# A change to a kernel

A Trainium2 kernel in Tile. Each change is traced through the code before it is run; then its result is given, and at the end why.

## The inputs

From the reference program:

~~~python
kernel_name = 'mk_adaln_d1_jaxref_r4_99c1df'
~~~

The reference program's inputs, by name, type and shape:

~~~text
L0_attn_u: float32 [16, 1024, 256]
L0_attn_log_A: float32 [256]
L0_attn_W_B: float32 [256, 256]
L0_attn_b_B: float32 [256]
L0_attn_W_C: float32 [256, 256]
L0_attn_b_C: float32 [256]
L0_attn_W_D: float32 [256, 256]
L0_attn_b_D: float32 [256]
L0_attn_log_dt: float32 [1]
L0_ffn_W_fc: float32 [1024, 256]
L0_ffn_W_proj: float32 [256, 1024]
L0_c: float32 [16, 256]
L0_wmod: float32 [256, 1536]
~~~

## The kernel

This version passes the check below.

~~~python
from contextlib import ExitStack
import numpy as np
import concourse.bass as bass
import concourse.tile as tile
from concourse import mybir
from concourse._compat import with_exitstack
from concourse.masks import make_identity
F32 = mybir.dt.float32
F32R = mybir.dt.float32r
AF = mybir.ActivationFunctionType
ALU = mybir.AluOpType
PSUM = bass.MemoryType.PSUM
P = 128
D = 256
KD = D // P
FF = 1024
KF = FF // P
NB = 16
T = 1024
TT = 512
SUB = TT // P
TILES = NB * T // TT
EPS = 1e-5
HIDB = 4
OB = 4
BETA, THRESHOLD, STEPS = 0.9, 1.0, 5
def spikes(y):
    one, mem, count = np.float32(THRESHOLD), np.float32(0), 0
    for _ in range(STEPS):
        reset = np.float32(mem - one > 0)
        mem = np.float32(np.float32(np.float32(BETA) * mem) + y) - reset * one
        count += int(mem - one > 0)
    return count
def spike_levels():
    levels = []
    for k in range(1, STEPS + 1):
        lo, hi = 0, int(np.float32(4.0).view(np.int32))
        while hi - lo > 1:
            mid = (lo + hi) // 2
            if spikes(np.int32(mid).view(np.float32)) < k:
                lo = mid
            else:
                hi = mid
        levels.append(float(np.int32(lo).view(np.float32)))
    return levels
class InOrder:
    def __init__(self, tc, engine):
        self.tc, self.engine = tc, engine
    def __getattr__(self, name):
        issue = getattr(self.engine, name)
        def issue_in_order(*args, **kwargs):
            return self.tc.keep_in_program_order(issue(*args, **kwargs))
        return issue_in_order
@with_exitstack
def adaln_kernel(ctx: ExitStack, tc: tile.TileContext, x, xq, w_bT, w_cT, w_dT, w_fcT, w_projT, cols,
                 wmod, out):
    nc = tc.nc
    V, S, PE, G, Q = (InOrder(tc, e) for e in (nc.vector, nc.scalar, nc.tensor, nc.gpsimd, nc.sync))
    levels = spike_levels()
    const = ctx.enter_context(tc.tile_pool(name="const", bufs=1))
    dram = ctx.enter_context(tc.tile_pool(name="dram", bufs=1, space=bass.MemoryType.DRAM))
    io = ctx.enter_context(tc.tile_pool(name="io", bufs=2))
    work = ctx.enter_context(tc.tile_pool(name="work", bufs=2))
    small = ctx.enter_context(tc.tile_pool(name="small", bufs=4))
    ps_f = ctx.enter_context(tc.tile_pool(name="ps_f", bufs=4, space=PSUM))
    ps_y = ctx.enter_context(tc.tile_pool(name="ps_y", bufs=2, space=PSUM))
    ps_p = ctx.enter_context(tc.tile_pool(name="ps_p", bufs=2, space=PSUM))
    def split(hi, lo, src, E=V):
        S.activation(hi, src, AF.Copy)
        E.tensor_tensor(lo, src, hi.bitcast(F32), ALU.subtract)
    xts, xqs = {}, {}
    def load(t):
        if t >= TILES:
            return
        xts[t] = io.tile([P, KD, TT], F32, tag="x", name=f"x_{t}", bufs=2)
        Q.dma_start(out=xts[t], in_=x[t])
    def load_q(t):
        if t >= TILES:
            return
        xqs[t] = io.tile([P, SUB, D], F32, tag="xq", name=f"xq_{t}", bufs=2)
        Q.dma_start(out=xqs[t], in_=xq[t])
    col = const.tile([P, KD * NB + 4 * KD + 1], F32, name="col")
    Q.dma_start(out=col, in_=cols)
    xqs[0] = io.tile([P, SUB, D], F32, tag="xq", name="xq_0", bufs=2)
    for s in (slice(0, 2), slice(2, 4)):
        Q.dma_start(out=xqs[0][:, s], in_=xq[0][:, s])
    cs = col[:, 0:KD * NB].rearrange("p (k b) -> p k b", k=KD)
    la, bb, bc, bd = (col[:, KD * (NB + n):KD * (NB + n + 1)] for n in range(4))
    ldt = col[:, KD * (NB + 4):]
    wm1 = work.tile([P, KD, 3 * D], F32, tag="hid", name="wm1", bufs=HIDB)
    wm2 = work.tile([P, KD, 3 * D], F32, tag="hid", name="wm2", bufs=HIDB)
    wm_v = wmod.rearrange("(k p) n -> p k n", p=P)
    Q.dma_start(out=wm1[:, :, D:2 * D], in_=wm_v[:, :, D:2 * D])
    fb, fcm, fd = (work.tile([P, KD, D], F32, tag="relu", name=n, bufs=3) for n in ("fb", "fc", "fd"))
    Q.dma_start(out=fb, in_=w_bT.rearrange("(k p) n -> p k n", p=P))
    Q.dma_start(out=wm1[:, :, 0:D], in_=wm_v[:, :, 0:D])
    Q.dma_start(out=fd, in_=w_dT.rearrange("(k p) n -> p k n", p=P))
    Q.dma_start(out=wm1[:, :, 2 * D:], in_=wm_v[:, :, 2 * D:3 * D])
    Q.dma_start(out=fcm, in_=w_cT.rearrange("(k p) n -> p k n", p=P))
    load_q(1)
    load(0)
    Q.dma_start(out=wm2, in_=wm_v[:, :, 3 * D:])
    ff = work.tile([P, KD, FF], F32, tag="hid", name="ff", bufs=HIDB)
    Q.dma_start(out=ff, in_=w_fcT.rearrange("(k p) n -> p k n", p=P))
    load_q(2)
    load(1)
    fp = work.tile([P, KF, D], F32, tag="hid", name="fp", bufs=HIDB)
    Q.dma_start(out=fp, in_=w_projT.rearrange("(k p) n -> p k n", p=P))
    load_q(3)
    ident = const.tile([P, P], F32, name="ident")
    make_identity(nc, ident)
    wb = const.tile([P, 2, KD, D], F32R, name="wb")
    wc = const.tile([P, 2, KD, D], F32R, name="wc")
    wd = const.tile([P, 2, KD, D], F32R, name="wd")
    wf = const.tile([P, 2, KD, FF], F32R, name="wf")
    wp = const.tile([P, 2, KF, D], F32R, name="wp")
    bias_b = const.tile([P, KD, NB], F32, name="bias_b")
    bias_f = const.tile([P, KF, NB], F32, name="bias_f")
    s1 = const.tile([P, KD, NB], F32, name="s1")
    s2 = const.tile([P, KD, NB], F32, name="s2")
    sa = const.tile([P, KD, NB], F32, name="sa")
    sb = const.tile([P, KD, NB], F32, name="sb")
    ga = const.tile([P, KD, NB], F32, name="ga")
    gac = const.tile([P, KD, NB], F32, name="gac")
    gb = const.tile([P, KD, NB], F32, name="gb")
    sil = const.tile([P, KD, NB], F32, name="sil")
    edt = const.tile([P, 1], F32, name="edt")
    ea = const.tile([P, KD], F32, name="ea")
    z = const.tile([P, KD], F32, name="z")
    abar = const.tile([P, KD], F32, name="abar")
    def silu_c():
        S.activation(sil, cs, AF.Exp, scale=-1.0)
        S.activation(edt, ldt, AF.Exp)
        S.activation(ea, la, AF.Exp)
        V.tensor_scalar(sil, sil, 1.0, None, ALU.add)
        V.reciprocal(sil, sil)
        V.tensor_tensor(sil, sil, cs, ALU.mult)
    def decay_steps():
        yield V.tensor_scalar(z, ea, edt, -1.0, ALU.mult, ALU.mult)
        yield V.tensor_scalar(z, z, -104.0, 1.0 / 256, ALU.max, ALU.mult)
        factor, r = 1.0, z
        for n in range(9, 1, -1):
            factor *= n
            yield V.scalar_tensor_tensor(abar, r, factor, z, ALU.add, ALU.mult)
            r = abar
        yield V.tensor_scalar(abar, abar, 1.0 / factor, None, ALU.mult)
        for _ in range(8):
            yield V.scalar_tensor_tensor(abar, abar, 2.0, abar, ALU.add, ALU.mult)
        yield V.tensor_scalar(abar, abar, 1.0, None, ALU.add)
    steps = decay_steps()
    def decay(n):
        for _ in range(n):
            next(steps, None)
    def columns(wm, which, name):
        ps = ps_f.tile([P, KD, NB], F32, tag="ps_f", name=f"ps_{name}")
        for m in range(KD):
            at = which * D + m * P
            for k in range(KD):
                PE.matmul(ps[:, m], lhsT=wm[:, k, at:at + P], rhs=sil[:, k], start=k == 0, stop=k == KD - 1)
        return ps
    def clipped(ps, dst, up, factor):
        S.activation(up, ps, AF.Abs)
        V.tensor_scalar(up, up, 0.25, factor, ALU.max, ALU.mult)
        V.tensor_scalar(dst, ps, 0.0, 2.0, ALU.is_ge, ALU.mult)
        V.scalar_tensor_tensor(dst, dst, -1.0, up, ALU.add, ALU.mult)
    PASSES = ((0, 0), (1, 0), (0, 1))
    def products(ps, w, v, first, last, stationary_w, passes=PASSES, shared=False):
        for n, (i, j) in enumerate(passes):
            for k in range(2):
                a, c = w(i, k), v(j, k)
                PE.matmul(ps, lhsT=a if stationary_w else c, rhs=c if stationary_w else a,
                          start=first and n == 0 and k == 0, stop=last and n == len(passes) - 1 and k == 1,
                          skip_group_check=shared)
    norms = {}
    eps = const.tile([P, 1], F32, name="eps")
    V.memset(eps, EPS)
    class Norm:
        pass
    def blocks_of(x):
        return lambda s: x[:, s]
    def moments(key, src, between=lambda: None, blocks=range(SUB)):
        if key not in norms:
            n = norms[key] = Norm()
            n.sts = [small.tile([P, 6], F32, tag=f"st{s}{key[0]}", name=f"st_{key}_{s}", bufs=2)
                     for s in range(SUB)]
        for s in blocks:
            V.bn_stats(norms[key].sts[s], src(s))
            between()
    def aggregate(key):
        n = norms[key]
        n.mv = small.tile([P, SUB, 2], F32, tag="mv", name=f"mv_{key}")
        for s in range(SUB):
            V.bn_aggr(n.mv[:, s], n.sts[s])
    def root_in(key, E):
        n = norms[key]
        n.v = small.tile([P, SUB], F32, tag="v", name=f"v_{key}")
        n.m = small.tile([P, SUB], F32, tag="m", name=f"m_{key}")
        E.tensor_scalar(n.v, n.mv[:, :, 1], EPS, 1.0, ALU.add, ALU.mult)
        E.tensor_scalar(n.m, n.mv[:, :, 0], -1.0, 1.0, ALU.mult, ALU.mult)
    def root(key):
        n = norms[key]
        n.q = small.tile([P, SUB], F32, tag="q", name=f"q_{key}")
        if hasattr(n, "v"):
            S.activation(n.q, n.v, AF.Sqrt)
        else:
            S.activation(n.q, n.mv[:, :, 1], AF.Sqrt, bias=eps)
    def root_inverse(key):
        q = norms[key].q
        V.reciprocal(q, q)
    def newton(key, E, between=lambda: None):
        n = norms[key]
        n.e = small.tile([P, SUB], F32, tag="e", name=f"e_{key}")
        n.r = small.tile([P, SUB], F32, tag="r", name=f"r_{key}")
        E.tensor_tensor(n.e, n.q, n.q, ALU.mult)
        between()
        E.tensor_tensor(n.e, n.e, n.v, ALU.mult)
        between()
        E.tensor_scalar(n.e, n.e, -0.5, 1.5, ALU.mult, ALU.add)
        between()
        E.tensor_tensor(n.r, n.q, n.e, ALU.mult)
        between()
        E.tensor_tensor(n.m, n.m, n.r, ALU.mult)
    def newton_v(key, between=lambda: None):
        n = norms[key]
        n.e, n.r, n.m = (small.tile([P, SUB], F32, tag=tag, name=f"{tag}_{key}") for tag in "erm")
        V.reciprocal(n.q, n.q)
        between()
        V.scalar_tensor_tensor(n.e, n.q, -0.5, n.q, ALU.mult, ALU.mult)
        between()
        V.scalar_tensor_tensor(n.e, n.mv[:, :, 1], EPS, n.e, ALU.add, ALU.mult)
        between()
        V.scalar_tensor_tensor(n.r, n.e, 1.5, n.q, ALU.add, ALU.mult)
        between()
        V.scalar_tensor_tensor(n.m, n.mv[:, :, 0], -1.0, n.r, ALU.mult, ALU.mult)
    def normalise(key, src):
        n = norms.pop(key)
        xn = work.tile([P, SUB, D], F32, tag="xn", name=f"xn_{key}", bufs=3)
        for s in range(SUB):
            dst, at = xn[:, s], src(s)
            if len(at.shape) == 3:
                dst = dst.rearrange("p (m f r) -> p f m r", m=KD, r=32)
                at = at.rearrange("p f (m r) -> p f m r", m=KD)
            S.activation(dst, at, AF.Identity, bias=n.m[:, s:s + 1], scale=n.r[:, s:s + 1])
        xns[key] = xn
    def normalise_by(key, src, engines):
        n = norms.pop(key)
        xn = work.tile([P, SUB, D], F32, tag="xn", name=f"xn_{key}", bufs=3)
        for s, E in enumerate(engines):
            if E is S:
                S.activation(xn[:, s], src(s), AF.Identity, bias=n.m[:, s:s + 1], scale=n.r[:, s:s + 1])
            else:
                E.tensor_scalar(xn[:, s], src(s), n.r[:, s:s + 1], n.m[:, s:s + 1], ALU.mult, ALU.add)
        xns[key] = xn
    def hop(key):
        w = work.tile([P, D // 32, SUB, 32], F32, tag="xn", name=f"w_{key}", bufs=3)
        V.transpose(w.rearrange("p j s u -> p s j u"),
                    xns.pop(key).rearrange("p s (j r) -> p s j r", r=32))
        d = dram.tile([D, TT], F32, tag=f"hop_{key[0]}", name=f"hop_{key}", bufs=2)
        dv = d.rearrange("(j r) (q c) -> q r j c", r=32, q=P // 32)
        for q in range(P // 32):
            Q.dma_start(out=dv[q], in_=w[32 * q:32 * q + 32].rearrange("r j s u -> r j (s u)"))
        v = work.tile([P, KD, TT], F32, tag="turned", name=f"v_{key}", bufs=3)
        Q.dma_start(out=v, in_=d.rearrange("(k p) t -> p k t", p=P))
        vs[key] = v
    def hop_back(t):
        w = work.tile([P, P // 32, SUB, KD, 32], F32, tag="xn", name=f"w_x{t}", bufs=3)
        V.transpose(w.rearrange("p q s m r -> p m (q s) r"),
                    x1s[t].rearrange("p m (j u) -> p m j u", u=32))
        d = dram.tile([P, SUB * D], F32, tag="hop_x", name=f"hop_x{t}", bufs=2)
        dv = d.rearrange("(q u) (f c) -> f u q c", u=32, f=P // 32)
        for f in range(P // 32):
            Q.dma_start(out=dv[f], in_=w[32 * f:32 * f + 32].rearrange("u q s m r -> u q (s m r)"))
        v = work.tile([P, P // 32, SUB, KD * 32], F32, tag="xm", name=f"xm_{t}", bufs=1)
        Q.dma_start(out=v.rearrange("p f s c -> p (f s c)"), in_=d)
        xms[t] = lambda s: v[:, :, s]
    def scale_of(key):
        t = int(key[1:])
        return (s1 if key[0] == "a" else s2)[:, :, t // 2:t // 2 + 1]
    def scaled_hi(key, src):
        hs[key] = work.tile([P, 2, KD, TT], F32R, tag="h", name=f"h_{key}", bufs=3)
        scale = scale_of(key)
        for k in range(KD):
            S.activation(hs[key][:, 0, k], src(k), AF.Identity, scale=scale[:, k])
    def scaled_lo(key, src):
        h, scale = hs[key], scale_of(key)
        for k in range(KD):
            V.scalar_tensor_tensor(h[:, 1, k], src(k), scale[:, k], h[:, 0, k].bitcast(F32),
                                   ALU.mult, ALU.subtract)
    def turned_hi(key):
        scaled_hi(key, lambda k: vs[key][:, k])
    def turned_lo(key):
        scaled_lo(key, lambda k: vs[key][:, k])
        vs.pop(key)
    pts = {}
    def transpose(key, pool=ps_f, tag="ps_f"):
        xn = xns.pop(key)
        for k in range(KD):
            ps = pts[key, k] = pool.tile([P, TT], F32, tag=tag, name=f"pt_{key}_{k}")
            for s in range(SUB):
                dst = ps[:, s * P:(s + 1) * P]
                if key[0] == "a":
                    dst = ps.rearrange("p (q s u) -> p s q u", s=SUB, u=32)[:, s]
                PE.transpose(dst, xn[:, s, k * P:(k + 1) * P], ident)
    def transpose_back(t, pool, tag):
        pm = [pool.tile([P, 2, D], F32, tag=tag, name=f"pm_{t}_{g}") for g in range(2)]
        for m in range(KD):
            for s in range(SUB):
                PE.transpose(pm[s // 2][:, s % 2, m * P:(m + 1) * P], x1s[t][:, m, s * P:(s + 1) * P], ident)
        xms[t] = lambda s: pm[s // 2][:, s % 2]
    ys, vs, xns, hs, xss, xsps, x1s, xms, relus, hids, accs, outs = ({} for _ in range(12))
    pbs = {}
    def state_input(t):
        h = hs[f"a{t}"]
        for m in range(KD):
            ps = pbs[t, m] = ps_f.tile([P, TT], F32, tag="ps_f", name=f"pb_{t}_{m}")
            products(ps, lambda i, k: wb[:, i, k, m * P:(m + 1) * P], lambda j, k: h[:, j, k], True, True, True)
    bus = {}
    def state_bias(t, blocks=range(KD)):
        b = t // 2
        for m in blocks:
            bu = bus[t, m] = work.tile([P, TT], F32, tag="bu", name=f"bu_{t}_{m}")
            S.activation(bu, pbs.pop((t, m)), AF.Identity, bias=bias_b[:, m, b:b + 1])
    def state_scan(t, blocks=range(KD)):
        if t not in xss:
            xss[t] = work.tile([P, KD, TT], F32, tag="xs", name=f"xs_{t}")
        for m in blocks:
            V.tensor_tensor_scan(xss[t][:, m], abar[:, m:m + 1].to_broadcast([P, TT]), bus.pop((t, m)),
                                 xss[t - 1][:, m, TT - 1:TT] if t % 2 else 0.0, ALU.mult, ALU.add)
    def state_hi(t, blocks=slice(0, KD)):
        if t not in xsps:
            xsps[t] = work.tile([P, 2, KD, TT], F32R, tag="xsp", name=f"xsp_{t}", bufs=1)
        S.activation(xsps[t][:, 0, blocks], xss[t][:, blocks], AF.Copy)
    def state_lo(t, blocks=slice(0, KD)):
        V.tensor_tensor(xsps[t][:, 1, blocks], xss[t][:, blocks], xsps[t][:, 0, blocks].bitcast(F32),
                        ALU.subtract)
    def mix_part(t, w, v, first, last):
        for passes in (PASSES[:2], PASSES[2:]):
            for m in range(KD):
                products(ys[t, m], lambda i, k: w[:, i, k, m * P:(m + 1) * P], lambda j, k: v[:, j, k],
                         first and passes[0] == PASSES[0], last and passes[0] != PASSES[0], True, passes, True)
    def mix_h(t):
        for m in range(KD):
            ys[t, m] = ps_y.tile([P, TT], F32, tag="ps_y", name=f"py_{t}_{m}")
        mix_part(t, wd, hs[f"a{t}"], True, False)
    def mix_xs(t):
        mix_part(t, wc, xsps[t], False, True)
    def x1_tile(t):
        x1s[t] = work.tile([P, KD, TT], F32, tag="x1", name=f"x1_{t}", bufs=4)
        return x1s[t]
    def mix_out_late(t):
        b, x1 = t // 2, x1_tile(t)
        for m in range(KD):
            S.activation(x1[:, m], ys.pop((t, m)), AF.Identity, bias=gac[:, m, b:b + 1], scale=ga[:, m, b:b + 1])
        for m in range(KD):
            V.tensor_tensor(x1[:, m], x1[:, m], xts[t][:, m], ALU.add)
    def residual(t, E=G):
        b = t // 2
        for m in range(KD):
            if E is S:
                S.activation(xts[t][:, m], xts[t][:, m], AF.Identity, bias=gac[:, m, b:b + 1])
            else:
                G.tensor_scalar(xts[t][:, m], xts[t][:, m], gac[:, m, b:b + 1], None, ALU.add)
    def mix_out(t):
        b, x1 = t // 2, x1_tile(t)
        for m in range(KD):
            V.scalar_tensor_tensor(x1[:, m], ys.pop((t, m)), ga[:, m, b:b + 1], xts[t][:, m], ALU.mult, ALU.add)
    def expand_begin(t, pair):
        b, h2 = t // 2, hs[f"b{t}"]
        a = relus[t, pair] = work.tile([P, 2, TT], F32, tag="relu", name=f"a_{t}_{pair}", bufs=3)
        ps = [ps_f.tile([P, TT], F32, tag="ps_f", name=f"pf_{t}_{2 * pair + j}") for j in range(2)]
        for j in range(2):
            m = 2 * pair + j
            products(ps[j], lambda i, k: wf[:, i, k, m * P:(m + 1) * P], lambda i, k: h2[:, i, k], True, True, True)
        def rest(part):
            if part == 0:
                for j in range(2):
                    S.activation(a[:, j], ps[j], AF.Relu, bias=bias_f[:, 2 * pair + j, b:b + 1])
            elif part == 1:
                S.activation(a, a, AF.Square)
            else:
                hid = hids[t, pair] = work.tile([P, 2, 2, TT], F32R, tag="hid", name=f"hid_{t}_{pair}", bufs=HIDB)
                S.activation(hid[:, 0], a, AF.Copy)
        return rest
    def expand(t, pair):
        rest = expand_begin(t, pair)
        for part in range(3):
            rest(part)
    def hidden_lo(t, pair, E=V):
        hid, a = hids[t, pair], relus.pop((t, pair))
        for j in (slice(0, 2),) if E is V else (slice(0, 1), slice(1, 2)):
            E.tensor_tensor(hid[:, 1, j], a[:, j], hid[:, 0, j].bitcast(F32), ALU.subtract)
    def contract_part(acc, hid, pair, m, cols, passes=PASSES, first=True):
        at = slice(m * P, (m + 1) * P)
        products(acc, lambda i, k: wp[:, i, 2 * pair + k, at], lambda i, k: hid[:, i, k, cols],
                 first and pair == 0 and passes[0] == PASSES[0], pair == KF // 2 - 1 and passes[-1] == PASSES[-1], True,
                 passes, True)
    def contract(t, pair):
        for passes in (PASSES[:2], PASSES[2:]):
            for m in range(KD):
                if (t, m) not in accs:
                    accs[t, m] = ps_p.tile([P, TT], F32, tag="ps_p", name=f"pp_{t}_{m}")
                contract_part(accs[t, m], hids[t, pair], pair, m, slice(None), passes)
    def spike(t, ps, at, between=lambda: None):
        o = outs[t, at] = work.tile(list(ps.shape), F32, tag="o", name=f"o_{t}", bufs=OB)
        V.tensor_scalar(o, ps, levels[0], None, ALU.is_gt)
        for n, level in enumerate(levels[1:]):
            V.scalar_tensor_tensor(o, ps, level, o, ALU.is_gt, ALU.add)
            if n == 0:
                between()
    def gated(t, at):
        b, m, o = t // 2, at[0], outs[t, at]
        S.activation(o, o, AF.Copy, scale=gb[:, m, b:b + 1])
    def output(t, at, E=G):
        b, (m, c) = t // 2, at
        o = outs.pop((t, at))
        cols = slice(c, c + o.shape[-1])
        if E is G:
            G.tensor_tensor(o, o, x1s[t][:, m, cols], ALU.add)
        else:
            V.scalar_tensor_tensor(o, o, gb[:, m, b:b + 1], x1s[t][:, m, cols], ALU.mult, ALU.add)
        Q.dma_start(out=out[t, :, m, cols], in_=o)
    def last_tile(t):
        b, h2 = t // 2, hs[f"b{t}"]
        half = TT // 2
        hid = {}
        def expand_half(g, pair):
            if pair not in hid:
                hid[pair] = work.tile([P, 2, 2, TT], F32R, tag="hid", name=f"hid_{t}_{pair}", bufs=HIDB)
            a = work.tile([P, 2, half], F32, tag="relu", name=f"a_{t}_{pair}_{g}", bufs=3)
            at = slice(g * half, (g + 1) * half)
            for j in range(2):
                m = 2 * pair + j
                ps = ps_f.tile([P, half], F32, tag="ps_f", name=f"pf_{t}_{m}_{g}")
                products(ps, lambda i, k: wf[:, i, k, m * P:(m + 1) * P], lambda i, k: h2[:, i, k, at],
                         True, True, True)
                S.activation(a[:, j], ps, AF.Relu, bias=bias_f[:, m, b:b + 1])
            S.activation(a, a, AF.Square)
            split(hid[pair][:, 0, :, at], hid[pair][:, 1, :, at], a)
        expand_half(0, 0)
        expand_half(0, 1)
        contract(t - 1, 3)
        for m in range(KD):
            output(t - 2, (m, 0))
        for m in range(KD):
            spike(t - 1, accs.pop((t - 1, m)), (m, 0))
            expand_half(0, 2 + m)
        acc = ps_p.tile([P, KD, half], F32, tag="ps_p", name=f"pp_{t}_0")
        for g in range(2):
            expand_half(1, g)
            gated(t - 1, (g, 0))
            output(t - 1, (g, 0))
            for pair in (2 * g, 2 * g + 1):
                for m in range(KD):
                    contract_part(acc[:, m], hid[pair], pair, m, slice(0, half), first=m == 0)
        spike(t, acc, (slice(0, KD), 0))
        for pair in (2, 3):
            expand_half(1, pair)
        o = outs[t, (slice(0, KD), 0)]
        for m in range(KD):
            S.activation(o[:, m], o[:, m], AF.Copy, scale=gb[:, m, b:b + 1])
        output(t, (slice(0, KD), 0))
        late = {}
        for m in range(KD):
            late[m] = ps_y.tile([P, half], F32, tag="ps_y", name=f"pp_{t}_{m}_1")
        for m, pairs in ((0, (0, 1, 2)), (1, (0,)), (0, (3,)), (1, (1, 2, 3))):
            for pair in pairs:
                contract_part(late[m], hid[pair], pair, m, slice(half, TT))
            if 3 in pairs:
                spike(t, late[m], (m, half))
                if m == 0:
                    gated(t, (m, half))
                output(t, (m, half), G if m == 0 else V)
    def halves(w, wt, n, at):
        S.activation(w[:, 0, n, at], wt[:, n, at], AF.Copy)
    def halves_lo(w, wt, n, at, E):
        E.tensor_tensor(w[:, 1, n, at], wt[:, n, at], w[:, 0, n, at].bitcast(F32), ALU.subtract)
    def fc(pair):
        return slice(None), slice(2 * pair * P, (2 * pair + 2) * P)
    def proj(pair):
        return slice(2 * pair, 2 * pair + 2), slice(None)
    zero = work.tile([P, TT], F32, tag="turned", name="zero", bufs=3)
    V.memset(zero, 0.0)
    ps_zero = ps_y.tile([P, TT], F32, tag="ps_y", name="ps_zero")
    def run_idle(n):
        for _ in range(n):
            PE.matmul(ps_zero, lhsT=zero[:, 0:P].bitcast(F32R), rhs=zero.bitcast(F32R), start=True, stop=True)
    run_idle(12)
    silu_c()
    S.activation(sa[:, 0, 0:1], edt, AF.Sqrt)
    ps_ca = columns(wm1, 1, "ca")
    run_idle(3)
    ps_sa = columns(wm1, 0, "sa")
    run_idle(3)
    decay(3)
    moments("a0", blocks_of(xqs[0]), between=lambda: decay(1))
    aggregate("a0")
    root("a0")
    S.activation(wb[:, 0], fb, AF.Identity, scale=edt)
    newton_v("a0", lambda: decay(1))
    normalise_by("a0", blocks_of(xqs[0]), (V, S, V, S))
    S.activation(sa, ps_sa, AF.Copy)
    V.tensor_scalar(s1, ps_ca, 1.0, None, ALU.add)
    V.scalar_tensor_tensor(wb[:, 1], fb, edt, wb[:, 0].bitcast(F32), ALU.mult, ALU.subtract)
    transpose("a0")
    decay(5)
    ps_bb = ps_p.tile([P, KD, NB], F32, tag="ps_p", name="ps_bb")
    for m in range(KD):
        for k in range(KD):
            PE.matmul(ps_bb[:, m], lhsT=fb[:, k, m * P:(m + 1) * P], rhs=sa[:, k],
                      start=k == 0, stop=k == KD - 1)
    scaled_hi("a0", lambda k: pts["a0", k])
    scaled_lo("a0", lambda k: pts["a0", k])
    S.activation(wd[:, 0], fd, AF.Copy)
    for m in range(KD):
        V.tensor_scalar(bias_b[:, m], ps_bb[:, m], bb[:, m:m + 1], edt, ALU.add, ALU.mult)
    decay(8)
    V.tensor_tensor(wd[:, 1], fd, wd[:, 0].bitcast(F32), ALU.subtract)
    S.activation(wc[:, 0], fcm, AF.Copy)
    state_input(0)
    state_bias(0)
    state_scan(0, (0,))
    moments("a1", blocks_of(xqs[1]), blocks=(0, 1))
    mix_h(0)
    ps_ga = columns(wm1, 2, "ga")
    ps_bd = ps_p.tile([P, KD, NB], F32, tag="ps_p", name="ps_bd")
    for m in range(KD):
        for k in range(KD):
            PE.matmul(ps_bd[:, m], lhsT=fd[:, k, m * P:(m + 1) * P], rhs=sa[:, k],
                      start=k == 0, stop=k == KD - 1)
    def shift_gate():
        S.activation(gac, ps_ga, AF.Abs)
        yield V.tensor_scalar(ga, ps_ga, 0.0, 2.0, ALU.is_ge, ALU.mult)
        yield V.tensor_scalar(gac, gac, 0.25, None, ALU.max)
        yield V.scalar_tensor_tensor(ga, ga, -1.0, gac, ALU.add, ALU.mult)
        for m in range(KD):
            yield V.tensor_scalar(gac[:, m], ps_bd[:, m], bc[:, m:m + 1], bd[:, m:m + 1], ALU.add, ALU.add)
        yield V.tensor_tensor(gac, gac, ga, ALU.mult)
    state_hi(0, slice(0, 1))
    state_scan(0, (1,))
    moments("a1", blocks_of(xqs[1]), blocks=(2, 3))
    aggregate("a1")
    root("a1")
    state_hi(0, slice(1, 2))
    V.tensor_tensor(wc[:, 1], fcm, wc[:, 0].bitcast(F32), ALU.subtract)
    state_lo(0, slice(0, 1))
    gates = shift_gate()
    newton_v("a1", lambda: next(gates, None))
    state_lo(0, slice(1, 2))
    for _ in gates:
        pass
    normalise_by("a1", blocks_of(xqs[1]), (S, S, V, S))
    mix_xs(0)
    transpose("a1")
    ps_cb = columns(wm2, 1, "cb")
    ps_sb = columns(wm2, 0, "sb")
    mix_out_late(0)
    V.tensor_scalar(s2, ps_cb, 1.0, None, ALU.add)
    scaled_hi("a1", lambda k: pts["a1", k])
    S.activation(sb, ps_sb, AF.Copy)
    transpose_back(0, ps_p, "ps_p")
    scaled_lo("a1", lambda k: pts["a1", k])
    moments("b0", xms[0])
    aggregate("b0")
    state_input(1)
    state_bias(1, (0,))
    root("b0")
    halves(wf, ff, *fc(0))
    state_bias(1, (1,))
    newton_v("b0")
    normalise_by("b0", xms[0], (V, S, V, S))
    halves_lo(wf, ff, *fc(0), V)
    mix_h(1)
    ps_bf = [ps_p.tile([P, n, NB], F32, tag="ps_p", name=f"ps_bf{n}") for n in (2, KF - 2)]
    def shift_f(ps, m0):
        for m in range(ps.shape[1]):
            for k in range(KD):
                PE.matmul(ps[:, m], lhsT=ff[:, k, (m0 + m) * P:(m0 + m + 1) * P], rhs=sb[:, k],
                          start=k == 0, stop=k == KD - 1)
    def shift_taken(ps, m0):
        V.tensor_copy(bias_f[:, m0:m0 + ps.shape[1]], ps)
    transpose("b0")
    shift_f(ps_bf[0], 0)
    scaled_hi("b0", lambda k: pts["b0", k])
    scaled_lo("b0", lambda k: pts["b0", k])
    shift_taken(ps_bf[0], 0)
    halves(wf, ff, *fc(1))
    halves_lo(wf, ff, *fc(1), G)
    load(2)
    def first_period():
        r0 = expand_begin(0, 0)
        moments("a2", blocks_of(xqs[2]))
        aggregate("a2")
        r0(0)
        root("a2")
        halves(wf, ff, *fc(2))
        state_scan(1)
        newton_v("a2")
        shift_f(ps_bf[1], 2)
        shift_taken(ps_bf[1], 2)
        r0(1)
        halves_lo(wf, ff, *fc(2), V)
        clipped(columns(wm2, 2, "gb"), gb, sil, 1.0 / STEPS)
        residual(2, S)
        r1 = expand_begin(0, 1)
        normalise_by("a2", blocks_of(xqs[2]), (S, V, S, V))
        load_q(4)
        hop("a2")
        r1(0)
        state_hi(1)
        state_lo(1)
        r0(2)
        hidden_lo(0, 0)
        halves(wp, fp, *proj(0))
        halves_lo(wp, fp, *proj(0), V)
        r1(1)
        r2 = expand_begin(0, 2)
        r1(2)
        hidden_lo(0, 1)
        halves(wp, fp, *proj(1))
        halves_lo(wp, fp, *proj(1), V)
        mix_xs(1)
        mix_out_late(1)
        r2(0)
        moments("a3", blocks_of(xqs[3]))
        aggregate("a3")
        root("a3")
        contract(0, 0)
        newton_v("a3")
        turned_hi("a2")
        turned_lo("a2")
        r2(1)
        transpose_back(1, ps_f, "ps_f")
        moments("b1", xms[1])
        aggregate("b1")
        normalise("a3", blocks_of(xqs[3]))
        load_q(5)
        hop("a3")
        root("b1")
        halves(wf, ff, *fc(3))
        newton_v("b1")
        halves_lo(wf, ff, *fc(3), V)
        contract(0, 1)
        r2(2)
        state_input(2)
        state_bias(2)
        state_scan(2)
        normalise("b1", xms[1])
        halves(wp, fp, *proj(2))
        halves_lo(wp, fp, *proj(2), V)
        hidden_lo(0, 2)
        mix_h(2)
        state_hi(2)
        state_lo(2)
        halves(wp, fp, *proj(3))
        halves_lo(wp, fp, *proj(3), V)
        r3 = expand_begin(0, 3)
        r3(0)
        moments("a4", blocks_of(xqs[4]))
        aggregate("a4")
        r3(1)
        r3(2)
        turned_hi("a3")
        turned_lo("a3")
        root("a4")
        newton_v("a4")
        hidden_lo(0, 3)
        normalise("a4", blocks_of(xqs[4]))
        hop("a4")
        contract(0, 2)
        transpose("b1")
        mix_xs(2)
        mix_out(2)
        hop_back(2)
        load(3)
        state_input(3)
        state_bias(3)
        scaled_hi("b1", lambda k: pts["b1", k])
        scaled_lo("b1", lambda k: pts["b1", k])
        state_scan(3)
        state_hi(3)
        state_lo(3)
        contract(0, 3)
        mix_h(3)
    def second_period():
        spike(0, accs.pop((0, 0)), (0, 0))
        spike(0, accs.pop((0, 1)), (1, 0))
        load(4)
        load_q(6)
        residual(3)
        expand(1, 0)
        expand(1, 1)
        hidden_lo(1, 0, G)
        moments("b2", xms[2])
        aggregate("b2")
        turned_hi("a4")
        root("b2")
        newton_v("b2")
        normalise("b2", xms[2])
        hidden_lo(1, 1)
        turned_lo("a4")
        hop("b2")
        mix_xs(3)
        mix_out(3)
        moments("a5", blocks_of(xqs[5]))
        expand(1, 2)
        hidden_lo(1, 2)
        hop_back(3)
        aggregate("a5")
        expand(1, 3)
        contract(1, 0)
        root("a5")
        newton_v("a5")
        contract(1, 1)
        hidden_lo(1, 3)
        state_input(4)
        state_bias(4)
        state_scan(4)
        turned_hi("b2")
        turned_lo("b2")
        normalise("a5", blocks_of(xqs[5]))
        hop("a5")
        contract(1, 2)
        state_hi(4)
        state_lo(4)
        mix_h(4)
        for m in range(KD):
            gated(0, (m, 0))
        contract(1, 3)
    def period(t):
        one, two, three, four = (t + n < TILES for n in range(1, 5))
        b1, a3, a4 = f"b{t + 1}", f"a{t + 3}", f"a{t + 4}"
        load(t + 3)
        load_q(t + 5)
        spike(t - 1, accs.pop((t - 1, 0)), (0, 0))
        if one:
            moments(b1, xms[t + 1])
            aggregate(b1)
        if t > 1:
            for m in range(KD):
                output(t - 2, (m, 0))
        if two:
            residual(t + 2)
        expand(t, 0)
        root(b1)
        if three:
            spike(t - 1, accs.pop((t - 1, 1)), (1, 0), lambda: newton_v(b1))
            expand(t, 1)
            normalise(b1, xms[t + 1])
            hidden_lo(t, 0)
            hidden_lo(t, 1)
            hop(b1)
        else:
            newton_v(b1)
            spike(t - 1, accs.pop((t - 1, 1)), (1, 0))
            normalise(b1, xms[t + 1])
            expand(t, 1)
            hop(b1)
            hidden_lo(t, 0)
            hidden_lo(t, 1)
        if four:
            moments(a4, blocks_of(xqs[t + 4]))
        if two:
            mix_xs(t + 2)
            mix_out(t + 2)
        if three:
            turned_hi(a3)
        expand(t, 2)
        if four:
            aggregate(a4)
            root_in(a4, G)
        if three:
            turned_lo(a3)
        if two:
            hop_back(t + 2)
        contract(t, 0)
        if four:
            root(a4)
            root_inverse(a4)
            newton(a4, G)
        hidden_lo(t, 2)
        contract(t, 1)
        if three:
            expand(t, 3)
        else:
            turned_hi(b1)
            turned_lo(b1)
            expand(t, 3)
        hidden_lo(t, 3)
        if three:
            state_input(t + 3)
            state_bias(t + 3)
            state_scan(t + 3)
        if three:
            turned_hi(b1)
            turned_lo(b1)
        if four:
            normalise(a4, blocks_of(xqs[t + 4]))
            hop(a4)
        contract(t, 2)
        if three:
            state_hi(t + 3)
            state_lo(t + 3)
            mix_h(t + 3)
        for m in range(KD):
            gated(t - 1, (m, 0))
        if three:
            contract(t, 3)
    def period_before_last(t):
        b1 = f"b{t + 1}"
        rest = expand_begin(t, 0)
        rest(0)
        moments(b1, xms[t + 1])
        aggregate(b1)
        root(b1)
        newton_v(b1)
        contract(t - 1, 3)
        rest(1)
        normalise(b1, xms[t + 1])
        rest(2)
        spike(t - 1, accs.pop((t - 1, 0)), (0, 0))
        hop(b1)
        for m in range(KD):
            output(t - 2, (m, 0))
        expand(t, 1)
        spike(t - 1, accs.pop((t - 1, 1)), (1, 0))
        hidden_lo(t, 0)
        expand(t, 2)
        hidden_lo(t, 1)
        rest = expand_begin(t, 3)
        rest(0)
        hidden_lo(t, 2)
        rest(1)
        contract(t, 0)
        rest(2)
        contract(t, 1)
        turned_hi(b1)
        turned_lo(b1)
        for m in range(KD):
            gated(t - 1, (m, 0))
        hidden_lo(t, 3)
        contract(t, 2)
    first_period()
    second_period()
    for t in range(2, TILES - 2):
        period(t)
    period_before_last(TILES - 2)
    last_tile(TILES - 1)
_INS = ["x", "xq", "w_bT", "w_cT", "w_dT", "w_fcT", "w_projT", "cols", "wmod"]
def kernel(L0_attn_u, L0_attn_log_A, L0_attn_W_B, L0_attn_b_B, L0_attn_W_C, L0_attn_b_C, L0_attn_W_D,
           L0_attn_b_D, L0_attn_log_dt, L0_ffn_W_fc, L0_ffn_W_proj, L0_c, L0_wmod):
    import concourse.bacc as bacc
    from concourse.bass_utils import run_bass_kernel_spmd
    def rows(v):
        v = np.asarray(v)
        return v.reshape(KD, P, -1).transpose(1, 0, 2).reshape(P, -1)
    laid = {
        "x": np.asarray(L0_attn_u).reshape(TILES, TT, KD, P).transpose(0, 3, 2, 1),
        "xq": np.asarray(L0_attn_u).reshape(TILES, P // 32, SUB, 32, D).transpose(0, 1, 3, 2, 4).reshape(TILES, P, SUB, D),
        "w_bT": np.asarray(L0_attn_W_B).T, "w_cT": np.asarray(L0_attn_W_C).T,
        "w_dT": np.asarray(L0_attn_W_D).T,
        "w_fcT": np.asarray(L0_ffn_W_fc).T, "w_projT": np.asarray(L0_ffn_W_proj).T,
        "cols": np.concatenate([rows(np.asarray(L0_c).T), rows(L0_attn_log_A), rows(L0_attn_b_B),
                                rows(L0_attn_b_C), rows(L0_attn_b_D),
                                np.broadcast_to(np.asarray(L0_attn_log_dt), (P, 1))], axis=1),
        "wmod": L0_wmod,
    }
    nc = bacc.Bacc("TRN2", target_bir_lowering=False, num_devices=1)
    arrays, args = {}, []
    for name in _INS:
        a = np.ascontiguousarray(laid[name])
        arrays[f"in_{name}"] = a
        args.append(nc.dram_tensor(f"in_{name}", a.shape, mybir.dt.from_np(a.dtype), kind="ExternalInput").ap())
    out = nc.dram_tensor("out_0", (TILES, P, KD, TT), F32, kind="ExternalOutput").ap()
    with tile.TileContext(nc) as tc:
        adaln_kernel(tc, *args, out)
    r = run_bass_kernel_spmd(nc, [arrays], core_ids=[0])
    laid_out = np.asarray(r.results[0]["out_0"]).reshape(TILES, P, KD, TT)
    return laid_out.transpose(0, 3, 2, 1).reshape(NB, T, D)
~~~

## The check

Each version is built for the chip and then run in the instruction-level simulator with its race detector on. The run must end, and the outputs must be finite and agree with the reference within bounds. A version can fail by a data race, a semaphore race, a deadlock, NaN or inf, wrong values, a read of memory that it has not written, or a refusal by the build. The simulator fills memory that was never written with NaN and refuses most reads of bytes that still belong to an earlier tile. Tile gives a tile its slot at its first write; tiles of one tag take their slots in the order in which the code first writes them, while other ready work may be reordered; a deadlock over slots is found when the kernel is built.

## Change 1, to the kernel above

~~~diff
--- before.py
+++ after.py
@@ -124,7 +124,8 @@
     gac = const.tile([P, KD, NB], F32, name="gac")
     gb = const.tile([P, KD, NB], F32, name="gb")
     sil = const.tile([P, KD, NB], F32, name="sil")
-    edt = const.tile([P, 1], F32, name="edt")
+    edt_eps = const.tile([P, 2], F32, name="edt")
+    edt, eps = edt_eps[:, 0:1], edt_eps[:, 1:2]
     ea = const.tile([P, KD], F32, name="ea")
     z = const.tile([P, KD], F32, name="z")
     abar = const.tile([P, KD], F32, name="abar")
@@ -172,7 +173,6 @@
                           start=first and n == 0 and k == 0, stop=last and n == len(passes) - 1 and k == 1,
                           skip_group_check=shared)
     norms = {}
-    eps = const.tile([P, 1], F32, name="eps")
     V.memset(eps, EPS)
     class Norm:
         pass
@@ -570,19 +570,19 @@
     normalise_by("b0", xms[0], (V, S, V, S))
     halves_lo(wf, ff, *fc(0), V)
     mix_h(1)
-    ps_bf = [ps_p.tile([P, n, NB], F32, tag="ps_p", name=f"ps_bf{n}") for n in (2, KF - 2)]
-    def shift_f(ps, m0):
-        for m in range(ps.shape[1]):
+    def shift_f(pair):
+        ps = ps_p.tile([P, 2, NB], F32, tag="ps_p", name=f"ps_bf{pair}")
+        for j in range(2):
+            m = 2 * pair + j
             for k in range(KD):
-                PE.matmul(ps[:, m], lhsT=ff[:, k, (m0 + m) * P:(m0 + m + 1) * P], rhs=sb[:, k],
+                PE.matmul(ps[:, j], lhsT=ff[:, k, m * P:(m + 1) * P], rhs=sb[:, k],
                           start=k == 0, stop=k == KD - 1)
-    def shift_taken(ps, m0):
-        V.tensor_copy(bias_f[:, m0:m0 + ps.shape[1]], ps)
+        return lambda: V.tensor_copy(bias_f[:, 2 * pair:2 * pair + 2], ps)
     transpose("b0")
-    shift_f(ps_bf[0], 0)
+    shift_taken = shift_f(0)
     scaled_hi("b0", lambda k: pts["b0", k])
     scaled_lo("b0", lambda k: pts["b0", k])
-    shift_taken(ps_bf[0], 0)
+    shift_taken()
     halves(wf, ff, *fc(1))
     halves_lo(wf, ff, *fc(1), G)
     load(2)
@@ -595,13 +595,12 @@
         halves(wf, ff, *fc(2))
         state_scan(1)
         newton_v("a2")
-        shift_f(ps_bf[1], 2)
-        shift_taken(ps_bf[1], 2)
+        shift_f(1)()
         r0(1)
         halves_lo(wf, ff, *fc(2), V)
-        clipped(columns(wm2, 2, "gb"), gb, sil, 1.0 / STEPS)
         residual(2, S)
         r1 = expand_begin(0, 1)
+        clipped(columns(wm2, 2, "gb"), gb, sil, 1.0 / STEPS)
         normalise_by("a2", blocks_of(xqs[2]), (S, V, S, V))
         load_q(4)
         hop("a2")
@@ -613,11 +612,13 @@
         halves(wp, fp, *proj(0))
         halves_lo(wp, fp, *proj(0), V)
         r1(1)
+        shift_f(2)()
         r2 = expand_begin(0, 2)
         r1(2)
         hidden_lo(0, 1)
         halves(wp, fp, *proj(1))
         halves_lo(wp, fp, *proj(1), V)
+        shift_f(3)()
         mix_xs(1)
         mix_out_late(1)
         r2(0)
~~~

### Trace

1. The hunks in order.
 - Hunk 1: `edt` becomes column 0 and `eps` column 1 of one const tile `[P, 2]`, named "edt".
 - Hunk 2: the separate `eps` tile goes; `V.memset(eps, EPS)` stays.
 - Hunk 3: the two `ps_bf` tiles (2 and 6 blocks) become one `[P, 2, NB]` tile of tag `ps_p` per pair. `shift_f(pair)` runs four matmuls and returns a lambda that copies into `bias_f`.
 - Hunk 4: `shift_f(1)()` replaces the six-block shift; `clipped(columns(wm2, 2, "gb"), ...)` moves behind `residual(2, S)` and `expand_begin(0, 1)`, changing the `ps_f` order.
 - Hunk 5: `shift_f(2)()` is added before `expand_begin(0, 2)`, and `shift_f(3)()` before `mix_xs(1)`.

2. Can the merged tile lose or mix values? `V.memset(eps, EPS)` writes bytes 4..7 of each partition, and `S.activation(edt, ldt, AF.Exp)` writes bytes 0..3. No instruction writes both columns. The first reader of `eps` is `root("a0")`, with `bias=eps`, traced after the memset. The first reader of `edt` is `S.activation(sa[:, 0, 0:1], edt, AF.Sqrt)`, after the Exp. The tile has its own name and variable, so it shares no slot with another const tile. Whether Tile orders the two disjoint writes or not, they touch different bytes.

3. Operand legality. `edt` and `eps` are `[P, 1]` fp32 views starting at byte 0 or 4 of the tile, and the Trainium skill page "SBUF — State Buffer" asks only for a start at a multiple of the element size. They serve as pointer scalars and as activation scale or bias, the same form as `n.r[:, s:s + 1]`. All start at partition 0. The `eps` name is bound before `root` runs. Legal.

4. Is every column of `bias_f` written before its reader?
 - Pair 0: `shift_taken()` runs before `first_period`; `r0(0)` reads columns 0 and 1.
 - Pair 1: `shift_f(1)()` precedes `r1(0)`, which reads columns 2 and 3.
 - Pair 2: `shift_f(2)()` precedes `r2(0)`, which reads columns 4 and 5.
 - Pair 3: `shift_f(3)()` precedes `r3(0)`, which reads columns 6 and 7.
 The slice `2 * pair:2 * pair + 2` gives 0:2, 2:4, 4:6, 6:8, covering all eight. Each lambda closes over the `ps` and `pair` of its own call.

5. Matmul arithmetic: for pair 3, `m` is 6 then 7, so lhsT is `ff[:, k, 768:896]` then `ff[:, k, 896:1024]`, inside FF = 1024. The output is `ps[:, 0]` and `ps[:, 1]`, 16 columns each; start is at k = 0 and stop at k = 1. Starting block 1 clears the has_written bits of the bank, as the Trainium skill page "PSUM — Partial Sum Buffer" says, yet block 0 is already complete and its data stays. The values agree with the old code.

6. Does an open accumulation share a bank with the new matmuls? `mix_h(1)` leaves `ys[1, m]` open in `ps_y`. The new tiles are in `ps_p`, a separate pool whose slots are padded to whole banks. `pp_0_0` and `pp_0_1`, also of `ps_p`, are not started until `contract(0, 0)`, after `shift_f(3)()`. No first_mm clear reaches an open group.

7. Slots of `ps_p`, bufs 2, in first-write order: ..., `pm_0_0`, `pm_0_1`, `ps_bf0`, `ps_bf1`, `ps_bf2`, `ps_bf3`, `pp_0_0`, `pp_0_1`.
 - `ps_bf0` and `ps_bf1` need the `pm_0` tiles released; their last reader is `normalise_by("b0", ...)`, traced earlier.
 - `ps_bf2` needs `ps_bf0`, read by `shift_taken()`; `ps_bf3` needs `ps_bf1`, read by the copy in `shift_f(1)()`.
 - `pp_0_0` and `pp_0_1` need the copies of pairs 2 and 3, both earlier.
 Every wait points backwards in the trace.

8. Slots of `ps_f`, bufs 4: `pb_1_0`, `pb_1_1`, `pt_b0_0`, `pt_b0_1`, `pf_0_0`, `pf_0_1`, `pf_0_2`, `pf_0_3`, `ps_gb`, `pf_0_4`, `pf_0_5`, `pm_1_0`, `pm_1_1`. Could `ps_gb` deadlock now that four `pf` tiles come before it?
 - `pf_0_2` and `pf_0_3` take the `pt_b0` slots, read by `scaled_hi` and `scaled_lo` earlier.
 - `ps_gb` takes the slot of `pf_0_0`, whose reader `r0(0)` comes before it in the trace. This closes the question.
 - `pf_0_4` takes that of `pf_0_1`, also read by `r0(0)`; `pf_0_5` that of `ps_gb` or `pf_0_2`, read by `clipped` and `r1(0)`, which both stand before `expand_begin(0, 2)`.
 - `pm_1_0` and `pm_1_1` need two of the slots of `pf_0_2`, `pf_0_3` (`r1(0)`) and `ps_gb`, read by `clipped`. Both are earlier.
 - `pb_2_0` and `pb_2_1` need `pf_0_4` and `pf_0_5`, read by `r2(0)` before `state_input(2)`.

9. The source weights share tag `hid`, bufs 4: `wm1`, `wm2`, `ff`, `fp`, then `hid_0_0`, `hid_0_1`, `hid_0_2`. `hid_0_0` is first written in `r0(2)` and `wm1` was last read by `columns(wm1, 2, "ga")`. `hid_0_1` is written in `r1(2)`; the moved gb columns still precede it. `hid_0_2` is written in `r2(2)`; `ff` is last read by `halves_lo(wf, ff, *fc(3), V)`, ahead of it, and `shift_f(3)` is earlier still. No late reader of `ff` or `wm2` was created.

10. `clipped` uses `sil` as scratch. The gb `columns` call is evaluated first and reads `sil` as rhs; then the Abs overwrites it, ordered by the write-after-read dependency. No later code reads `sil`. `gb` is first read by `gated(0, ...)` in `second_period`. `sb`, read by all four shifts, is written once, by `S.activation(sb, ps_sb, AF.Copy)`.

11. In-order queues around the move. ScalarE: `residual(2, S)`, Abs, then `normalise_by`'s parts, `r1(0)`. The residual needs `x_2`, loaded by `load(2)` into the slot of `x_0`, whose reader `mix_out_late(0)` is past. PE: `pf_0_2`/`pf_0_3` wait for wf pair 1, whose low half GpSimd writes earlier, and then the gb columns follow. VectorE copies of pairs 2 and 3 wait only on matmuls just before them. PE then needs only VectorE work that stands earlier in the trace than the PE instruction that needs it. No cycle.

12. Weighing: every read has an earlier writer, every slot wait points to an earlier reader, and sums are unchanged. The riskiest new access is `ps_gb` taking the fifth place in the four-slot `ps_f` ring; it closes on `r0(0)` standing before `expand_begin(0, 1)`. The forecast is a pass.

Verdict before the run: it passes the check (chance of passing: 95 in 100).

### Result

The version passed the check.

## Why change 1 passed

A near version deadlocked:

~~~text
DeadlockException: Deadlock detected!
Tile ps_bf3_663 (needed by I-664, InstMatmult from kernel.py::52) is waiting for a slot of tag 'ps_p' of pool 'ps_p' (bufs=2); all of that tag's slots are held by pp_0_0_641, pp_0_1_646.
If the tiles on a line above must be live at the same time, raise bufs= for their tag or give some of them another tag.
  line 875, in kernel: with tile.TileContext(nc) as tc:
~~~

From that version to this one:

~~~diff
--- before.py
+++ after.py
@@ -619,4 +619,5 @@
         halves(wp, fp, *proj(1))
         halves_lo(wp, fp, *proj(1), V)
+        shift_f(3)()
         mix_xs(1)
         mix_out_late(1)
@@ -627,5 +628,4 @@
         contract(0, 0)
         newton_v("a3")
-        shift_f(3)()
         turned_hi("a2")
         turned_lo("a2")
~~~

The easiest break is the two-slot `ps_p` tag. The change turns two shift tiles into four, and the accumulators `pp_0_0` and `pp_0_1` need both slots. `contract(0, 0)` starts them, and they are read only by the `spike(0, ...)` calls in `second_period`, after `contract(0, 3)`. No shift tile fits in between. The printed version places `shift_f(3)()` before `mix_xs(1)`, hence before `contract(0, 0)`. Its trailing call issues the copy into `bias_f` at once, so each shift tile can release its slot before the accumulators need it.

The near version has `shift_f(3)()` after `contract(0, 0)` and `newton_v("a3")`. Its message says `ps_bf3_663` waits for a slot while `pp_0_0_641` and `pp_0_1_646` hold both. The cycle follows from the code: the waiting matmul stands ahead of `contract(0, 1)` to `contract(0, 3)` in TensorE program order, and those must finish before `spike` can free a slot. The pair 3 relu also needs that shift as bias. The deciding rule is in the code (`bufs=2` and the order of first writes), and the message confirms it.

The delayed `columns(wm2, 2, "gb")` is safe in `ps_f`: `r0(0)` has already read `pf_0_0`.

On a chip. No chip run of this version is shown, and a pass in the simulator leaves that open.

The trace in hindsight. The forecast was right. Step 7 decided it: it lists `ps_bf2` and `ps_bf3` ahead of `pp_0_0` and `pp_0_1` and closes with the copies of pairs 2 and 3 coming earlier. The near version reverses that order for `ps_bf3`. Step 12 names the fifth `ps_f` allocation as the riskiest access; the near run shows that the `ps_p` order is a real breaking point, and step 7 had closed it. The pass settles in the simulator the doubts about the shared `edt`/`eps` tile, the late `ps_gb` and the coverage of `bias_f`. No step rests on left-out lines.

To carry over. When a short-lived PSUM tile is split or moved within a tag that long-lived accumulators also use, list the first writes of that tag in order. Check that each short tile is written and read before the accumulators fill the slots, or after their last read.
